# Rework of the attention prologue: pair 1 projected early into its own banks and staging buffers, double-buffered early maxima, and new head-spread semaphore accounting

A Trainium2 kernel in raw Bass, reviewed for correctness before it was run.

## The reference

~~~python
import numpy as np
import jax
import jax.numpy as jnp
def _softmax(x, axis=-1):
    return jax.nn.softmax(x, axis=axis)
def _gelu(x):
    return jax.nn.gelu(x, approximate=True)
def _silu(x):
    return jax.nn.silu(x)
def _sigmoid(x):
    return jax.nn.sigmoid(x)
def _layernorm(x, axis=-1, eps=1e-05):
    m = jnp.mean(x, axis=axis, keepdims=True)
    v = jnp.var(x, axis=axis, keepdims=True)
    return (x - m) / jnp.sqrt(v + eps)
def _scatter_add(tgt, idx, src, axis=0):
    return tgt.at[idx].add(src)
def _segment_sum(src, seg, n):
    return jax.ops.segment_sum(src, seg, n)
kernel_name = 'mk_seq_postln_d1_jaxref_r8_cdbf9e'
def setup_inputs(seed: int=0):
    np.random.seed(seed)
    _w = jnp.asarray
    def _L0_attn_setup():
        import jax, jax.numpy as jnp
        import numpy as np
        N_HEADS = 16
        HEAD_DIM = 64
        DIM = 128
        BATCH = 2
        SEQ = 256
        key = jax.random.key(seed)
        ks = jax.random.split(key, 6)
        hd = N_HEADS * HEAD_DIM
        scale_in = 1.0 / np.sqrt(DIM)
        scale_out = 1.0 / np.sqrt(hd)
        return {'x': jax.random.normal(ks[0], (BATCH, SEQ, DIM), dtype=jnp.float32), 'Wq': jax.random.normal(ks[1], (DIM, hd), dtype=jnp.float32) * scale_in, 'Wk': jax.random.normal(ks[2], (DIM, hd), dtype=jnp.float32) * scale_in, 'Wv': jax.random.normal(ks[3], (DIM, hd), dtype=jnp.float32) * scale_in, 'Wo': jax.random.normal(ks[4], (hd, DIM), dtype=jnp.float32) * scale_out, 'bo': jnp.zeros((DIM,), dtype=jnp.float32)}
    _L0_attn_in = _L0_attn_setup()
    def _L0_ffn_setup():
        import jax, jax.numpy as jnp
        import numpy as np
        TOP_K = 2
        key = jax.random.key(seed)
        k1, k2, k3, k4 = jax.random.split(key, 4)
        B, S, H, F, E = (2, 256, 128, 352, 8)
        hidden_states = jax.random.normal(k1, (B, S, H), dtype=jnp.float32)
        wqkv = jax.random.normal(k2, (3 * E, H), dtype=jnp.float32) * 0.02
        w1 = jax.random.normal(k3, (E, 2 * F, H), dtype=jnp.float32) * 0.02
        w2 = jax.random.normal(k4, (E, H, F), dtype=jnp.float32) * 0.02
        return {'hidden_states': hidden_states, 'wqkv': wqkv, 'w1': w1, 'w2': w2}
    _L0_ffn_in = _L0_ffn_setup()
    _d = {'L0_attn_x': _L0_attn_in['x'], 'L0_attn_Wq': _L0_attn_in['Wq'], 'L0_attn_Wk': _L0_attn_in['Wk'], 'L0_attn_Wv': _L0_attn_in['Wv'], 'L0_attn_Wo': _L0_attn_in['Wo'], 'L0_attn_bo': _L0_attn_in['bo'], 'L0_ffn_wqkv': _L0_ffn_in['wqkv'], 'L0_ffn_w1': _L0_ffn_in['w1'], 'L0_ffn_w2': _L0_ffn_in['w2']}
    _x0 = _d['L0_attn_x']
    _d['L0_attn_x'] = jax.random.normal(jax.random.fold_in(jax.random.key(seed), 1), (2, 1024, 128), dtype=_x0.dtype)
    del _x0
    return _d
def reference(L0_attn_x, L0_attn_Wq, L0_attn_Wk, L0_attn_Wv, L0_attn_Wo, L0_attn_bo, L0_ffn_wqkv, L0_ffn_w1, L0_ffn_w2):
    def _L0_attn_ref(x, Wq, Wk, Wv, Wo, bo):
        import jax, jax.numpy as jnp
        import numpy as np
        N_HEADS = 16
        HEAD_DIM = 64
        DIM = 128
        BATCH = 2
        SEQ = 256
        b, s, _ = x.shape
        q = (x @ Wq).reshape(b, s, N_HEADS, HEAD_DIM)
        k = (x @ Wk).reshape(b, s, N_HEADS, HEAD_DIM)
        v = (x @ Wv).reshape(b, s, N_HEADS, HEAD_DIM)
        dot = jnp.einsum('bihd,bkhd->bhik', q, k)
        w = jax.nn.softmax(dot / jnp.sqrt(jnp.float32(HEAD_DIM)), axis=-1)
        a = jnp.einsum('bhij,bjhd->bihd', w, v)
        a = a.reshape(b, s, N_HEADS * HEAD_DIM)
        return a @ Wo + bo
    def _L0_ffn_ref(hidden_states, wqkv, w1, w2):
        import jax, jax.numpy as jnp
        import numpy as np
        TOP_K = 2
        b, s, h = hidden_states.shape
        E = w1.shape[0]
        mixed = hidden_states @ wqkv.T
        q, k, v = jnp.split(mixed, 3, axis=-1)
        q = q.astype(jnp.float32)
        k = k.astype(jnp.float32)
        v = v.astype(jnp.float32)
        attn = jax.nn.softmax(q[..., :, None] * k[..., None, :], axis=-1)
        logits = jnp.einsum('bsej,bsj->bse', attn, v).reshape(-1, E)
        top_logits, idx = jax.lax.top_k(logits, TOP_K)
        scores = jax.nn.softmax(top_logits.astype(jnp.float32), axis=-1).astype(hidden_states.dtype)
        N = b * s
        x = hidden_states.reshape(N, h)
        token_ids = jnp.repeat(jnp.arange(N), TOP_K)
        expert_ids = idx.reshape(-1)
        x_rep = x[token_ids]
        out = jnp.zeros_like(x_rep)
        for e in range(E):
            h1 = x_rep @ w1[e].T
            a, g = jnp.split(h1, 2, axis=-1)
            he = jax.nn.silu(a) * g @ w2[e].T
            out = out + jnp.where((expert_ids == e)[:, None], he, jnp.zeros((), out.dtype))
        out = out * scores.reshape(-1, 1)
        combined = out.reshape(N, TOP_K, h).sum(axis=1)
        return combined.reshape(b, s, h)
    x = L0_attn_x
    x = _layernorm(x + _L0_attn_ref(x, L0_attn_Wq, L0_attn_Wk, L0_attn_Wv, L0_attn_Wo, L0_attn_bo), axis=-1)
    x = _layernorm(x + _L0_ffn_ref(x, L0_ffn_wqkv, L0_ffn_w1, L0_ffn_w2), axis=-1)
    return x
_drawn_inputs = setup_inputs
def setup_inputs(seed=0):
    import zlib
    import numpy as np
    out = dict(_drawn_inputs(seed))
    spreads = {'L0_attn_bo': (0.0, 0.1)}
    factors = {'L0_ffn_wqkv': 8.0, 'L0_ffn_w1': 8.0, 'L0_ffn_w2': 8.0}
    for name, (base, spread) in spreads.items():
        noise = np.random.default_rng([zlib.crc32(name.encode()), seed]).standard_normal(out[name].shape)
        drawn = base * np.exp(spread * noise) if base else spread * noise
        out[name] = jnp.asarray(drawn.astype(out[name].dtype))
    for name, factor in factors.items():
        out[name] = (out[name] * factor).astype(out[name].dtype)
    return out
~~~

## The kernel before

This version passed the check below.

Parts that the change does not touch are left out, as marked.

~~~python
from contextlib import ExitStack
import concourse.bass as bass
from concourse import mybir
ALU = mybir.AluOpType
ACT = mybir.ActivationFunctionType
AX = mybir.AxisListType
F32 = mybir.dt.float32
F32R = mybir.dt.float32r
F16 = mybir.dt.float16
I32 = mybir.dt.int32
P = 128
B, S, D = 2, 1024, 128
H, HD = 16, 64
E, F = 8, 352
T = B * S // P
TB = S // P
PAIRS = B * H // 2
VW = 2 * HD + 1
EPS = 1e-5
SCALE = HD ** -0.5
EXP_BIAS = 4.0
V_TOP = 32768.0
QK_TOP = 4096.0
XW_TOP = 16384.0
MAX_UNIT = 32768.0
QK_UNIT = QK_TOP / (D * XW_TOP * XW_TOP)
V_UNIT = V_TOP / (D * XW_TOP * XW_TOP)
CH = 8
PCH = 2 * CH
HALF = PAIRS // 2
LEAD_S = 3
LEAD_M = 14
PRO_MISC = 9
P1_TILE = 8
PRO_V = T
JOBS = {0: ("values", 0), 1: ("maxima", 1), 2: ("project", 0), 4: ("project", 1), 6: ("project", 2), 8: ("project", 3),
        10: ("maxima", 0), 11: ("turn", 0), 12: ("add", 0), 13: ("turn", 1), 14: ("add", 1), 15: ("values", 1)}
def jobs_of(pp):
    def has(kind, k):
        if kind == "project":
            return pp + 2 < PAIRS
        if kind == "maxima":
            return k == 1 or pp + 1 < PAIRS
        if kind == "values":
            return pp < 12 if k else pp in (1, 3, 5, 7)
        return pp > 0
    left = [(slot, kind, k) for slot, (kind, k) in JOBS.items() if has(kind, k)]
    return {slot: (kind, k, number) for number, (slot, kind, k) in enumerate(left)}
def first_job(pp):
    return PRO_MISC + sum(len(jobs_of(i)) for i in range(pp))
def projected(pp):
    return first_job(pp) + 1 + max(number for kind, _, number in jobs_of(pp).values() if kind == "project")
def value_tile(j):
    batch, j = divmod(j, 2 * TB)
    h, i = divmod(j, TB)
    return batch * TB + i, h
F_CHUNKS = [(0, 128), (128, 128), (256, 96)]
def attention(nc, io, mem):
    with ExitStack() as ctx:
        sb = lambda name, shape, dt: ctx.enter_context(nc.sbuf_tensor(name, shape, dt))
        sem = lambda name: ctx.enter_context(nc.semaphore(name))
# ... lines 62 to 77 left out
        k_hl = sb("k_hl", [P, 2, 2, S], F16)
        k_h1 = sb("k_h1", [P, 2, 2, S], F16)
        v = sb("v", [P, T, H, VW], F16)
        mx = sb("mx", [P, 2, TB], F32)
        negm = sb("negm", [TB, 2, P], F16)
        p32 = sb("p32", [P, 4, 1024], F32)
        ph = sb("ph", [P, 4, 1024], F16)
        pl = sb("pl", [P, 4, 1024], F16)
        rec = sb("rec", [P, 4], F32)
        aoT = sb("aoT", [P, 4, P], F32)
        sps = ctx.enter_context(nc.psum_tensor("sps", [P, 2, 1024], F32))
        mps = ctx.enter_context(nc.psum_tensor("mps", [P, 1024], F32))
        ops = ctx.enter_context(nc.psum_tensor("ops", [P, 512], F32))
        misc = ctx.enter_context(nc.psum_tensor("misc", [P, 512], F32))
        O = ops[:, 0:4 * (HD + 1)].rearrange("p (q c) -> p q c", c=HD + 1)
        xT = p32[:, 0:2, :].rearrange("p n c -> p (n c)")
        v32 = p32[:, 2:4, :].rearrange("p n (h c) -> p (n h) c", h=2)
        w32 = pl[:, 2:4, :].rearrange("p n c -> p (n c)").bitcast(F32)
        w_raw = [ph[:, 0:2, :].rearrange("p n c -> p (n c)").bitcast(F32),
                 ph[:, 2:4, :].rearrange("p n c -> p (n c)").bitcast(F32),
                 pl[:, 0:2, :].rearrange("p n c -> p (n c)").bitcast(F32)]
        p_banks = [misc[:], ops[:], mps[:, 0:512], mps[:, 512:1024]]
        s_x, s_xT, s_bo = sem("s_x"), sem("s_xT"), sem("s_bo")
        s_w = [sem("s_wq"), sem("s_wk"), sem("s_wv")]
        s_top, s_alltop, s_bound = sem("s_top"), sem("s_alltop"), sem("s_bound")
        s_wvlo, s_wv32 = sem("s_wvlo"), sem("s_wv32")
        s_zero, s_ident, s_ones, s_xbo = sem("s_zero"), sem("s_ident"), sem("s_ones"), sem("s_xbo")
        s_v32, s_scaled = sem("s_v32"), sem("s_scaled")
        s_vps, s_vhi, s_vlo = sem("s_vps"), sem("s_vhi"), sem("s_vlo")
        s_wo, s_negm = sem("s_wo"), sem("s_negm")
        s_head = [sem("s_head0"), sem("s_head1")]
        s_scores, s_maxmm, s_misc, s_pv = sem("s_scores"), sem("s_maxmm"), sem("s_misc"), sem("s_pv")
        s_exp, s_hi = sem("s_exp"), sem("s_hi")
        s_mx, s_used, s_oevac = sem("s_mx"), sem("s_used"), sem("s_oevac")
        s_whi, s_wlo, s_xhi, s_xlo = sem("s_whi"), sem("s_wlo"), sem("s_xhi"), sem("s_xlo")
        s_rec, s_init, s_subp, s_pad = sem("s_rec"), sem("s_init"), sem("s_subp"), sem("s_pad")
        block = ctx.enter_context(nc.Block())
        @block.sync
        def _(sp):
            def spread_head(par, a):
                r = slice(HD * a, HD * a + HD)
                for dst, src in ((q_hh[0:HD, par, a, :], hi[r, 0, :]), (q_hh[HD:P, par, a, :], hi[r, 0, :]),
                                 (q_lm[0:HD, par, a, :], lo[r, 0, :]), (k_hl[0:HD, par, a, :], hi[r, 1, :]),
                                 (k_hl[HD:P, par, a, :], lo[r, 1, :]), (k_h1[0:HD, par, a, :], hi[r, 1, :])):
                    sp.dma_start(dst, src).then_inc(s_head[a], 16)
            sp.dma_start(w_raw[0], io["Wq"]).then_inc(s_w[0], 16)
            sp.dma_start(xT, io["xT"]).then_inc(s_xT, 16)
            sp.dma_start(w_raw[1], io["Wk"]).then_inc(s_w[1], 16)
            sp.dma_start(w_raw[2], io["Wv"]).then_inc(s_w[2], 16)
            sp.dma_start(mem["y"][:], io["x"].rearrange("b (t p) d -> p (b t) d", p=P)).then_inc(s_x, 16)
            sp.dma_start(bo[:], io["bo"].rearrange("(a d) -> a d", a=1).broadcast_to([P, D])).then_inc(s_bo, 16)
            sp.wait_ge(s_used, 4)
            spread_head(0, 0)
            spread_head(0, 1)
            sp.wait_ge(s_used, 8)
            for a in range(2):
                sp.wait_ge(s_head[a], 96)
                spread_head(1, a)
            for pp in range(PAIRS):
                par = pp % 2
                wo_row = pp % HALF * P
                if pp:
                    sp.wait_ge(s_misc, first_job(pp))
                    sp.wait_ge(s_wo, 16 * pp)
                sp.dma_start(mem["wo"][:, par, :], io["Wo"][wo_row:wo_row + P, :]).then_inc(s_wo, 16)
                if pp + 2 < PAIRS:
                    sp.wait_ge(s_used, projected(pp))
                    for a in range(2):
                        sp.wait_ge(s_scores, PCH * pp + CH * (a + 1))
                        sp.wait_ge(s_head[a], 96 * pp + 192)
                        spread_head(par, a)
                if pp == 1:
                    sp.wait_ge(s_pad, 2)
                    sp.dma_start(io["sorted"].rearrange("(n p) c -> p n c", p=P),
                                 mem["pad"][:].unsqueeze(1).broadcast_to([P, NB, ROW])).then_inc(mem["s_padded"], 16)
            for a in range(2):
                sp.wait_ge(s_head[a], 96 * PAIRS)
            sp.wait_ge(s_wo, 16 * PAIRS)
        @block.tensor
        def _(pe):
            def scores(pp, a, c, n):
                par = pp % 2
                half, kk = divmod(c, CH // 2)
                q = slice(half * 512, half * 512 + 512)
                if c == 0:
                    pe.wait_ge(s_head[a], 96 * pp + 96)
                    pe.wait_ge(s_negm, 16 * (2 * pp + a) + 16)
                buf = c % 2
                if n >= 2:
                    pe.wait_ge(s_exp, n - 1)
                for kt in range(2):
                    k = slice((2 * kk + kt) * P, (2 * kk + kt + 1) * P)
                    out = sps[:, buf, kt * 512:(kt + 1) * 512]
                    nc.tensor.matmul(out, k_hl[:, par, a, k], q_hh[:, par, a, q], start=True, stop=False)
                    mm = nc.tensor.matmul(out, k_h1[0:HD + 1, par, a, k], q_lm[0:HD + 1, par, a, q],
                                          start=False, stop=True)
                mm.then_inc(s_scores, 1)
            def maxima(item):
                pp, i = divmod(item, PCH)
                a, qt = divmod(i, TB)
                par = pp % 2
                if qt == 0:
                    pe.wait_ge(s_head[a], 96 * pp + 96)
                if item:
                    pe.wait_ge(s_mx, item)
                for kh in range(2):
                    mm = nc.tensor.matmul(mps[:, kh * 512:(kh + 1) * 512], q_hh[:, par, a, qt * P:(qt + 1) * P],
                                          k_hl[:, par, a, kh * 512:(kh + 1) * 512], start=True, stop=True)
                mm.then_inc(s_maxmm, 1)
            def three_products(out, a, b):
                a_hi, a_lo = a
                b_hi, b_lo = b
                nc.tensor.matmul(out, a_hi, b_hi, start=True, stop=False)
                nc.tensor.matmul(out, a_hi, b_lo, start=False, stop=False)
                return nc.tensor.matmul(out, a_lo, b_hi, start=False, stop=True)
            def values_of(j, out):
                t, h = value_tile(j)
                x, w = slice(t * P, (t + 1) * P), slice(h * 512, (h + 1) * 512)
                return three_products(out, (xT_hi[:, x], xT_lo[:, x]), (w_hi[:, 2, w], w_lo[:, 2, w]))
            def early_values(j):
                if j >= 4:
                    pe.wait_ge(s_v32, j - 3)
                values_of(j, sps[:, j // 2 % 2, j % 2 * 512:(j % 2 + 1) * 512]).then_inc(s_vps, 1)
            def project(pp, k, out):
                batch, it = divmod(pp, HALF)
                x = slice(batch * S + k % 2 * 512, batch * S + k % 2 * 512 + 512)
                w = slice(it * P, (it + 1) * P)
                return three_products(out, (w_hi[:, k // 2, w], w_lo[:, k // 2, w]), (xT_hi[:, x], xT_lo[:, x]))
            def turn_maxima(a, job, items):
                pe.wait_ge(s_mx, items)
                pe.wait_ge(s_used, job)
                nc.tensor.transpose(misc[0:TB, 0:P], mx[:, a, :], mem["ident"][:]).then_inc(s_misc, 1)
            def turn_output(par, half, job, units):
                pe.wait_ge(s_oevac, units)
                pe.wait_ge(s_used, job)
                for q in range(4):
                    mm = nc.tensor.transpose(misc[:, q * P:(q + 1) * P], mem["ao"][:, par, 4 * half + q, :],
                                             mem["ident"][:])
                mm.then_inc(s_misc, 1)
            def project_output(par, job, loads):
                pe.wait_ge(s_wo, loads)
                pe.wait_ge(s_used, job)
                for q in range(4):
                    mm = nc.tensor.matmul(misc[:, q * P:(q + 1) * P], aoT[:, q, :], mem["wo"][:, par, :],
                                          start=True, stop=True)
                mm.then_inc(s_misc, 1)
            def values(pp, a, c, n):
                batch, it = divmod(pp, HALF)
                half, kk = divmod(c, CH // 2)
                pe.wait_ge(s_subp, n + 1)
                if n == 0:
                    pe.wait_ge(s_vlo, PRO_V)
                if kk == 0 and n:
                    pe.wait_ge(s_oevac, 4 * pp + 2 * a + half)
                buf = c % 4
                for kt in range(2):
                    vt = v[:, batch * TB + 2 * kk + kt, 2 * it + a, :]
                    for q in range(4):
# ... lines 236 to 238 left out
                        nc.tensor.matmul(O[:, q, 0:HD], ph[:, buf, w], vt[:, HD + 1:VW],
                                         start=False, stop=False, skip_group_check=True)
                        mm = nc.tensor.matmul(O[:, q, :], pl[:, buf, w], vt[:, 0:HD + 1], start=False,
                                              stop=(kk == CH // 2 - 1 and kt == 1 and q == 3), skip_group_check=True)
                mm.then_inc(s_pv, 1)
            pe.wait_ge(s_xhi, 1)
            pe.wait_ge(s_xlo, 1)
            for k in range(4):
                if k % 2 == 0:
                    pe.wait_ge(s_whi, k // 2 + 1)
                    pe.wait_ge(s_wlo, k // 2 + 1)
                project(0, k, p_banks[k]).then_inc(s_misc, 1)
            pe.wait_ge(s_whi, 3)
            pe.wait_ge(s_wvlo, 1)
            for t in range(PRO_V + 2):
                if t < PRO_V:
                    early_values(t)
                if P1_TILE <= t < P1_TILE + 4:
                    pe.wait_ge(s_used, 4 + t - P1_TILE)
                    project(1, t - P1_TILE, misc[:]).then_inc(s_misc, 1)
                if t == PRO_V + 2 - LEAD_M:
                    pe.wait_ge(s_used, 4)
                    pe.wait_ge(s_ident, 1)
                if t >= PRO_V + 2 - LEAD_M:
                    item = t - (PRO_V + 2 - LEAD_M)
                    maxima(item)
                    if item == TB:
                        turn_maxima(0, PRO_MISC - 1, TB)
            pe.wait_ge(s_v32, PRO_V)
            pe.wait_ge(s_init, 1)
            for n in range(LEAD_S):
                scores(0, 0, n, n)
            pe.wait_ge(s_xlo, 2)
            value = PRO_V
            for pp in range(PAIRS):
                par = pp % 2
                jobs, job = jobs_of(pp), first_job(pp)
                for s in range(PCH):
                    n = PCH * pp + s
                    if n + LEAD_S < PAIRS * PCH:
                        ahead, t = divmod(n + LEAD_S, PCH)
                        scores(ahead, t // CH, t % CH, n + LEAD_S)
                    values(pp, s // CH, s % CH, n)
                    if n + LEAD_M < PAIRS * PCH:
                        maxima(n + LEAD_M)
                    if s in jobs:
                        kind, k, number = jobs[s]
                        j = job + number
                        if kind == "turn":
                            turn_output(1 - par, k, j, 4 * pp)
                        if kind == "add":
                            project_output(1 - par, j, 16 * pp)
                        if kind == "maxima":
                            turn_maxima(k, j, PCH * pp + (16 if k else 24))
                        if kind == "project":
                            pe.wait_ge(s_used, j)
                            project(pp + 2, k, misc[:]).then_inc(s_misc, 1)
                        if kind == "values":
                            pe.wait_ge(s_used, j)
                            values_of(value, misc[:]).then_inc(s_misc, 1)
                            value += 1
        @block.scalar
        def _(act):
            def exps(n):
                act.wait_ge(s_scores, n + 1)
                nc.scalar.activation(p32[:, n % 4, :], sps[:, n % 2, :], ACT.Exp, bias=EXP_BIAS, scale=escale[:, 0:1])
                nc.scalar.activation(ph[:, n % 4, :], sps[:, n % 2, :], ACT.Exp, bias=EXP_BIAS,
                                     scale=escale[:, 0:1]).then_inc(s_exp, 1)
            def send_max(par, a, jobs, sent):
                act.wait_ge(s_used, jobs)
                if sent:
                    act.wait_ge(s_negm, sent)
                act.dma_start(q_lm[HD:HD + 1, par, a, :], negm[:, a, :]).then_inc(s_negm, 16)
            def round_piece(k, job, spread, src=misc[:]):
                if spread is not None and k == 0:
                    for a in range(2):
                        act.wait_ge(s_head[a], spread)
                act.wait_ge(s_misc, job + 1)
                nc.scalar.activation(hi[:, k // 2, k % 2 * 512:(k % 2 + 1) * 512], src, ACT.Copy,
                                     scale=QK_UNIT).then_inc(s_hi, 1)
            def take_turned(job):
                act.wait_ge(s_misc, job + 1)
                nc.scalar.activation(aoT[:].rearrange("p q t -> p (q t)"), misc[:], ACT.Copy,
                                     scale=vinv[:, 0:1]).then_inc(s_used, 1)
            def value_rows(j):
                t, h = value_tile(j)
                return v[:, t, h * H // 2:(h + 1) * H // 2, 0:HD]
            def early_high_values(j):
                act.wait_ge(s_vps, j + 1)
# ... lines 328 to 330 left out
                nc.scalar.activation(value_rows(j), src.rearrange("p (h c) -> p h c", c=HD), ACT.Copy,
                                     scale=V_UNIT).then_inc(s_vhi, 1)
                nc.scalar.activation(v32[:, j % 4, :], src, ACT.Copy, scale=V_UNIT).then_inc(s_v32, 1)
            def high_values(j, job):
                act.wait_ge(s_misc, job + 1)
                nc.scalar.activation(value_rows(j), misc[:].rearrange("p (h c) -> p h c", c=HD), ACT.Copy,
                                     scale=V_UNIT).then_inc(s_vhi, 1)
            def high_weights(k):
                nc.scalar.activation(w_hi[:, k, :], w_raw[k], ACT.Copy, scale=scales[:, k + 1:k + 2]).then_inc(s_whi, 1)
            act.wait_ge(s_bound, 2)
            nc.scalar.activation(xT_hi[:, 0:S], xT[:, 0:S], ACT.Copy, scale=scales[:, 0:1]).then_inc(s_xhi, 1)
            high_weights(0)
            high_weights(1)
            high_weights(2)
            for k in range(4):
                round_piece(k, k, None, p_banks[k])
            for t in range(PRO_V):
                early_high_values(t)
                if P1_TILE <= t < P1_TILE + 4:
                    round_piece(t - P1_TILE, 4 + t - P1_TILE, 96)
                if t == PRO_V - 2:
                    send_max(0, 0, PRO_MISC, None)
                if t == 1:
                    nc.scalar.activation(xT_hi[:, S:], xT[:, S:], ACT.Copy, scale=scales[:, 0:1]).then_inc(s_xhi, 1)
            act.wait_ge(s_xlo, 2)
            act.wait_ge(s_wvlo, 1)
            act.wait_ge(s_vlo, PRO_V)
            act.wait_ge(s_scaled, 2)
            for n in range(LEAD_S):
                exps(n)
            value = PRO_V
            for pp in range(PAIRS):
                par = pp % 2
                jobs, job = jobs_of(pp), first_job(pp)
                for s in range(PCH):
                    kind, k, number = jobs.get(s - 1, (None, 0, 0))
                    if kind == "maxima":
                        send_max(par if k else 1 - par, k, job + number + 1, 32 * pp + (16 if k else 32))
                    if PCH * pp + s + LEAD_S < PAIRS * PCH:
                        exps(PCH * pp + s + LEAD_S)
                    kind, k, number = jobs.get(s, (None, 0, 0))
                    if kind == "project":
                        round_piece(k, job + number, 96 * pp + 192)
                    if kind == "turn":
                        take_turned(job + number)
                    if kind == "values":
                        high_values(value, job + number)
                        value += 1
            act.wait_ge(s_negm, 16 * 2 * PAIRS)
        @block.gpsimd
        def _(pool):
            def low_parts(n):
                pool.wait_ge(s_exp, n + 1)
                nc.gpsimd.tensor_tensor(pl[:, n % 4, :], p32[:, n % 4, :], ph[:, n % 4, :],
                                        ALU.subtract).then_inc(s_subp, 1)
            nc.gpsimd.memset(mem["ident"][:], 0.0).then_inc(s_zero, 1)
# ... lines 387 to 392 left out
            pool.wait_ge(s_pad, 2)
            nc.gpsimd.memset(k_h1[HD:HD + 1], MAX_UNIT).then_inc(s_init, 1)
            pool.wait_ge(s_init, 1)
            pool.wait_ge(s_top, 4)
            nc.gpsimd.partition_all_reduce(alltops[:], tops[:], P, bass.bass_isa.ReduceOp.max).then_inc(s_alltop, 1)
            def early_low_values(j):
                t, h = value_tile(j)
                rows = v[:, t, h * H // 2:(h + 1) * H // 2, :]
                pool.wait_ge(s_v32, j + 1)
                nc.gpsimd.tensor_tensor(rows[:, :, HD + 1:VW], v32[:, j % 4, :].rearrange("p (h c) -> p h c", c=HD),
                                        rows[:, :, 0:HD], ALU.subtract).then_inc(s_vlo, 1)
            pool.wait_ge(s_bound, 2)
            pool.wait_ge(s_w[2], 16)
            nc.gpsimd.tensor_scalar(w32[:], w_raw[2], scales[:, 3:4], None, ALU.mult).then_inc(s_wv32, 1)
            pool.wait_ge(s_whi, 3)
            pool.wait_ge(s_wv32, 1)
# ... lines 409 to 413 left out
            nc.gpsimd.tensor_tensor(mem["y"][:], mem["y"][:], bo[:].unsqueeze(1).broadcast_to([P, T, D]),
                                    ALU.add).then_inc(s_xbo, 1)
            for n in range(PAIRS * PCH):
                low_parts(n)
        @block.vector
        def _(dve):
            def reduce_max(item):
                pp, i = divmod(item, PCH)
                dve.wait_ge(s_maxmm, item + 1)
                nc.vector.tensor_reduce(mx[:, i // TB, i % TB:i % TB + 1], mps[:], AX.X, ALU.max).then_inc(s_mx, 1)
            def low_values(j):
                t, h = value_tile(j)
                rows = v[:, t, h * H // 2:(h + 1) * H // 2, :]
                dve.wait_ge(s_vhi, j + 1)
                nc.vector.scalar_tensor_tensor(
                    out=rows[:, :, HD + 1:VW], in0=misc[:].rearrange("p (h c) -> p h c", c=HD), scalar=V_UNIT,
                    in1=rows[:, :, 0:HD], op0=ALU.mult, op1=ALU.subtract)\
                    .then_inc(s_used, 1)
            def rest_of_piece(k, pieces, src=misc[:]):
                dve.wait_ge(s_hi, pieces)
                cols = slice(k % 2 * 512, (k % 2 + 1) * 512)
                nc.vector.scalar_tensor_tensor(out=lo[:, k // 2, cols], in0=src, scalar=QK_UNIT,
                                               in1=hi[:, k // 2, cols], op0=ALU.mult,
                                               op1=ALU.subtract).then_inc(s_used, 1)
            def negate_maxima(a, job, sent):
                if sent is not None:
                    dve.wait_ge(s_negm, sent)
                dve.wait_ge(s_misc, job + 1)
                nc.vector.tensor_scalar(negm[:, a, :], misc[0:TB, 0:P], -1.0 / MAX_UNIT, None,
                                        ALU.mult).then_inc(s_used, 1)
            def add_output(pp, half, job):
                dve.wait_ge(s_misc, job + 1)
                tiles = slice(pp // HALF * TB + 4 * half, pp // HALF * TB + 4 * half + 4)
                y = mem["y"][:, tiles, :]
                nc.vector.tensor_tensor(y, misc[:].rearrange("p (q d) -> p q d", q=4), y, ALU.add).then_inc(s_used, 1)
            def normalise(par, a, half, unit):
                dve.wait_ge(s_pv, 4 * unit + 4)
                nc.vector.reciprocal(rec[:], O[:, :, HD]).then_inc(s_rec, 1)
                dve.wait_ge(s_rec, unit + 1)
                nc.vector.tensor_tensor(mem["ao"][:, par, 4 * half:4 * half + 4, a * HD:(a + 1) * HD], O[:, :, 0:HD],
                                        rec[:].unsqueeze(2).broadcast_to([P, 4, HD]),
                                        ALU.mult).then_inc(s_oevac, 1)
            def low_inputs(batch):
                x = slice(batch * S, (batch + 1) * S)
                dve.wait_ge(s_xhi, batch + 1)
                nc.vector.scalar_tensor_tensor(out=xT_lo[:, x], in0=xT[:, x], scalar=scales[:, 0:1], in1=xT_hi[:, x],
                                               op0=ALU.mult, op1=ALU.subtract).then_inc(s_xlo, 1)
            def low_weights(k):
                dve.wait_ge(s_whi, k + 1)
                nc.vector.scalar_tensor_tensor(out=w_lo[:, k, :], in0=w_raw[k], scalar=scales[:, k + 1:k + 2],
                                               in1=w_hi[:, k, :], op0=ALU.mult, op1=ALU.subtract).then_inc(s_wlo, 1)
            nc.vector.memset(v[:, :, :, HD:HD + 1].rearrange("p t h o -> p (t h) o"), 1.0).then_inc(s_ones, 1)
            for column, loaded, part in ((1, s_w[0], w_raw[0]), (0, s_xT, xT), (2, s_w[1], w_raw[1]), (3, s_w[2], w_raw[2])):
                dve.wait_ge(loaded, 16)
# ... lines 468 to 470 left out
            dve.wait_ge(s_alltop, 1)
            nc.vector.tensor_scalar(bound[:], alltops[:], 1.0 / XW_TOP, 1e-30, ALU.mult, ALU.max).then_inc(s_bound, 1)
            dve.wait_ge(s_bound, 1)
            nc.vector.reciprocal(scales[:], bound[:]).then_inc(s_bound, 1)
            dve.wait_ge(s_bound, 2)
            low_inputs(0)
            low_weights(0)
            low_weights(1)
            for k in range(4):
                rest_of_piece(k, k + 1, p_banks[k])
            nc.vector.tensor_scalar(qk_bound[:], bound[:, 1:3], bound[:, 0:1], 1.0 / QK_UNIT, ALU.mult,
                                    ALU.mult).then_inc(s_scaled, 1)
            nc.vector.tensor_scalar(vinv[:], bound[:, 3:4], bound[:, 0:1], 1.0 / V_UNIT, ALU.mult, ALU.mult)
            dve.wait_ge(s_scaled, 1)
            nc.vector.scalar_tensor_tensor(out=escale[:], in0=qk_bound[:, 0:1], scalar=SCALE, in1=qk_bound[:, 1:2],
                                           op0=ALU.mult, op1=ALU.mult).then_inc(s_scaled, 1)
            for t in range(PRO_V + 2):
                if t == 2:
                    low_inputs(1)
                if P1_TILE <= t < P1_TILE + 4:
                    rest_of_piece(t - P1_TILE, 5 + t - P1_TILE)
                if t >= PRO_V + 2 - LEAD_M:
                    item = t - (PRO_V + 2 - LEAD_M)
                    reduce_max(item)
                    if item == TB:
                        negate_maxima(0, PRO_MISC - 1, None)
            dve.wait_ge(s_xbo, 1)
            value = PRO_V
            late = (None, 0, 0)
            for pp in range(PAIRS):
                par = pp % 2
                jobs, job = jobs_of(pp), first_job(pp)
                for s in range(PCH):
                    n = PCH * pp + s
                    if s in (4, 8, 12):
                        u = s // 4 - 1
# ... lines 507 to 525 left out
                normalise(par, 1, 1, 4 * pp + 3)
def norm_statistics(nc, k, src, stats, mv, s_var, then):
    tiles = range(4 * k, 4 * k + 4)
    for t in tiles:
# ... lines 530 to 542 left out
def norm_root(nc, act, k, n, mv, rstd, s_var, s_root):
    act.wait_ge(s_var, n + 1)
    nc.scalar.activation(rstd[:, 4 * k:4 * k + 4], mv[:, 4 * k:4 * k + 4, 1], ACT.Sqrt).then_inc(s_root, 1)
def norm_apply(nc, act, k, n, src, rstd, shift, s_shifted, s_normed):
    act.wait_ge(s_shifted, n + 1)
    for t in range(4 * k, 4 * k + 4):
        nc.scalar.activation(src[:, t, :], src[:, t, :], ACT.Identity, bias=shift[:, t:t + 1],
                             scale=rstd[:, t:t + 1]).then_inc(s_normed, 1)
NB = 2 * T + E - 1
ROW = D + 2
NOWHERE = 1 << 20
def mixture(nc, io, mem):
    GROUPS = T // 4
    XB = 6
    YB = 4
    with ExitStack() as ctx:
        sb = lambda name, shape, dt: ctx.enter_context(nc.sbuf_tensor(name, shape, dt))
        sem = lambda name: ctx.enter_context(nc.semaphore(name))
# ... lines 561 to 605 left out
        bank = ctx.enter_context(nc.psum_tensor("bank", [P, 8, 512], F32))
# ... lines 607 to 652 left out
        def _(pe):
# ... lines 654 to 658 left out
            for half in range(2):
                pe.wait_ge(s_aoT, half + 1)
                for q in range(4):
                    mm = nc.tensor.matmul(bank[:, 3 + half, q * D:(q + 1) * D], aoT[:, half, q * P:(q + 1) * P],
                                          mem["wo"][:, 1, :], start=True, stop=True)
                mm.then_inc(s_wout, 1)
            def turn(k):
                if k >= 2:
# ... lines 667 to 671 left out
            def mix(k):
# ... lines 673 to 677 left out
                if (k + 1) % (TB // 4) == 0:
                    mm.then_inc(s_mixmm, 1)
            turn(0)
            turn(1)
# ... lines 682 to 694 left out
            def turn_block(i):
                pe.wait_ge(s_xb[i % XB], 16 * (i // XB) + 16)
                if i >= 2:
                    pe.wait_ge(s_xlo, i - 1)
                nc.tensor.transpose(x_of(i), xb[:, i % XB, 0:D], mem["ident"][:]).then_inc(s_xt, 1)
            def hidden(i, owner_of):
                pe.wait_ge(s_xlo, i + 1)
                if i >= 2:
                    pe.wait_ge(s_he, i - 1)
                for out, o in ((a_of(i), 0), (g_of(i), F)):
# ... lines 705 to 708 left out
                    mm = nc.tensor.matmul(out, x_lo[:, i % 2, :], w_hi, start=False, stop=True)
                mm.then_inc(s_h, 1)
            def turn_hidden(i):
                pe.wait_ge(s_he, i + 1)
# ... lines 713 to 717 left out
            def down(i, owner_of):
# ... lines 719 to 721 left out
                for c, (off, n) in enumerate(F_CHUNKS):
                    w = w2[0:n, bass.ds(owner_of, 1), c, :].rearrange("p e d -> p (e d)")
                    mm = nc.tensor.matmul(y_bank, heT[0:n, i % 2, c * P:(c + 1) * P], w, start=(c == 0),
                                          stop=(c == len(F_CHUNKS) - 1))
                mm.then_inc(s_ymm, 1)
            pe.wait_ge(s_owner, 1)
            turn_block(0)
# ... lines 729 to 742 left out
        def _(act):
# ... lines 744 to 746 left out
            for half in range(2):
                act.wait_ge(s_ao, half + 1)
                nc.scalar.activation(aoT[:, half, :], bank[:, half, :], ACT.Copy,
                                     scale=mem["vinv"][:, 0:1]).then_inc(s_aoT, 1)
            norm_root(nc, act, 0, 0, mv, rstd, s_var, s_root)
            for k in range(GROUPS):
# ... lines 753 to 757 left out
            def take_mixed(b):
                act.wait_ge(s_mixmm, b + 1)
                nc.scalar.copy(mixed[:, b * TB:(b + 1) * TB, :].rearrange("p t c -> p (t c)"),
                               mps[b]).then_inc(s_mixed, 1)
            def exp_products(b, n):
                act.wait_ge(s_shift, n)
# ... lines 764 to 779 left out
            def take_block(i):
                act.wait_ge(s_xt, i + 1)
                if i >= 2:
                    act.wait_ge(s_h, i - 1)
                nc.scalar.copy(x_hi[:, i % 2, :], x_of(i)).then_inc(s_xhi, 1)
            def silus(i):
                act.wait_ge(s_h, i + 1)
# ... lines 787 to 789 left out
            def weigh(i):
# ... lines 791 to 793 left out
                nc.scalar.activation(yb[:, i % YB, :], y_bank, ACT.Copy,
                                     scale=xb[:, i % XB, D + 1:D + 2]).then_inc(s_yb, 1)
            take_block(0)
            take_block(1)
# ... lines 798 to 810 left out
        def _(pool):
# ... lines 812 to 838 left out
            for t in range(T):
                for slot in range(2):
                    nc.gpsimd.indirect_dma_start(io["sorted"][:, :], bass.IndirectOffsetOnAxis(where_i[:, slot, t:t + 1], 0),
                                                 rows[:, slot, t, :], None).then_inc(s_sent, 16)
            for k in range(YB):
                pool.wait_ge(s_yout[k], 16 * len(range(k, NB, YB)))
# ... lines 845 to 849 left out
        def _(dve):
# ... lines 851 to 921 left out
            def places():
# ... lines 923 to 938 left out
                then(nc.vector.tensor_reduce(owner[:], passed[:], AX.X, ALU.add))
                nc.vector.tensor_scalar(owner_i[:], owner[:], float(E - 1), None, ALU.min).then_inc(s_owner, 1)
            gate_products(0)
            gate_logits(0, 1)
# ... lines 943 to 952 left out
            def split_block(i):
                dve.wait_ge(s_xhi, i + 1)
                nc.vector.tensor_tensor(x_lo[:, i % 2, :], x_of(i), x_hi[:, i % 2, :], ALU.subtract).then_inc(s_xlo, 1)
            def gated(i):
# ... lines 957 to 986 left out
def bass_transformer_layer_moe(nc, x, xT, Wq, Wk, Wv, Wo, bo, wqkvT, w1T, w2T, out):
    io = dict(x=x, xT=xT, Wq=Wq, Wk=Wk, Wv=Wv, Wo=Wo, bo=bo, wqkvT=wqkvT, w1T=w1T, w2T=w2T, out=out)
    io["sorted"] = nc.dram_tensor("sorted", [NB * P, ROW], F32, kind="Internal").ap()
    io["returned"] = nc.dram_tensor("returned", [NB * P, D], F32, kind="Internal").ap()
    with ExitStack() as ctx:
        sb = lambda name, shape, dt: ctx.enter_context(nc.sbuf_tensor(name, shape, dt))
        mem = {
            "pad": sb("pad", [P, ROW], F32),
            "s_padded": ctx.enter_context(nc.semaphore("s_padded")),
# ... lines 996 to 1003 left out
def kernel(L0_attn_x, L0_attn_Wq, L0_attn_Wk, L0_attn_Wv, L0_attn_Wo, L0_attn_bo, L0_ffn_wqkv, L0_ffn_w1, L0_ffn_w2):
# ... lines 1005 to 1018 left out
    for name, a in ins.items():
        a = np.ascontiguousarray(a)
        arrays[f"in_{name}"] = a
        args.append(nc.dram_tensor(f"in_{name}", a.shape, mybir.dt.from_np(a.dtype), kind="ExternalInput").ap())
    args.append(nc.dram_tensor("out_0", (B, S, D), F32, kind="ExternalOutput").ap())
# ... lines 1024 to 1027 left out
~~~

## The change

The change shortens the serial start of the attention phase. Pair 1's projections run straight after pair 0's, into the four `sps` banks, and are split into `hi1`/`lo1`, which reuse the SBUF of the raw Wq and Wk. The first 14 row-maximum products alternate between `mps` and the joined `ops`/`misc` banks, so TensorE can fill one while VectorE reduces the other. The four copies that head 0 of pair 0 needs first move to a semaphore of their own, `s_first`, and `spreads(a, pairs)` corrects the `s_head` counts for them.

~~~diff
--- before.py
+++ after.py
@@ -30,10 +30,10 @@
 HALF = PAIRS // 2
 LEAD_S = 3
 LEAD_M = 14
 PRO_MISC = 9
-P1_TILE = 8
 PRO_V = T
+assert LEAD_M + 2 == PRO_V
 JOBS = {0: ("values", 0), 1: ("maxima", 1), 2: ("project", 0), 4: ("project", 1), 6: ("project", 2), 8: ("project", 3),
         10: ("maxima", 0), 11: ("turn", 0), 12: ("add", 0), 13: ("turn", 1), 14: ("add", 1), 15: ("values", 1)}
 def jobs_of(pp):
     def has(kind, k):
@@ -49,8 +49,10 @@
 def first_job(pp):
     return PRO_MISC + sum(len(jobs_of(i)) for i in range(pp))
 def projected(pp):
     return first_job(pp) + 1 + max(number for kind, _, number in jobs_of(pp).values() if kind == "project")
+def spreads(a, pairs):
+    return 96 * pairs - (64 if a == 0 else 0)
 def value_tile(j):
     batch, j = divmod(j, 2 * TB)
     h, i = divmod(j, TB)
     return batch * TB + i, h
@@ -86,36 +88,39 @@
         rec = sb("rec", [P, 4], F32)
         aoT = sb("aoT", [P, 4, P], F32)
         sps = ctx.enter_context(nc.psum_tensor("sps", [P, 2, 1024], F32))
         mps = ctx.enter_context(nc.psum_tensor("mps", [P, 1024], F32))
-        ops = ctx.enter_context(nc.psum_tensor("ops", [P, 512], F32))
-        misc = ctx.enter_context(nc.psum_tensor("misc", [P, 512], F32))
+        pair_bank = ctx.enter_context(nc.psum_tensor("pair_bank", [P, 2, 512], F32))
+        ops, misc = pair_bank[:, 0, :], pair_bank[:, 1, :]
+        early_mps = [mps[:], pair_bank[:].rearrange("p n c -> p (n c)")]
         O = ops[:, 0:4 * (HD + 1)].rearrange("p (q c) -> p q c", c=HD + 1)
         xT = p32[:, 0:2, :].rearrange("p n c -> p (n c)")
         v32 = p32[:, 2:4, :].rearrange("p n (h c) -> p (n h) c", h=2)
         w32 = pl[:, 2:4, :].rearrange("p n c -> p (n c)").bitcast(F32)
         w_raw = [ph[:, 0:2, :].rearrange("p n c -> p (n c)").bitcast(F32),
                  ph[:, 2:4, :].rearrange("p n c -> p (n c)").bitcast(F32),
                  pl[:, 0:2, :].rearrange("p n c -> p (n c)").bitcast(F32)]
         p_banks = [misc[:], ops[:], mps[:, 0:512], mps[:, 512:1024]]
+        p1_banks = [sps[:, k // 2, k % 2 * 512:(k % 2 + 1) * 512] for k in range(4)]
+        hi1, lo1 = ph[:, 0:2, :], ph[:, 2:4, :]
         s_x, s_xT, s_bo = sem("s_x"), sem("s_xT"), sem("s_bo")
         s_w = [sem("s_wq"), sem("s_wk"), sem("s_wv")]
         s_top, s_alltop, s_bound = sem("s_top"), sem("s_alltop"), sem("s_bound")
         s_wvlo, s_wv32 = sem("s_wvlo"), sem("s_wv32")
         s_zero, s_ident, s_ones, s_xbo = sem("s_zero"), sem("s_ident"), sem("s_ones"), sem("s_xbo")
         s_v32, s_scaled = sem("s_v32"), sem("s_scaled")
         s_vps, s_vhi, s_vlo = sem("s_vps"), sem("s_vhi"), sem("s_vlo")
         s_wo, s_negm = sem("s_wo"), sem("s_negm")
-        s_head = [sem("s_head0"), sem("s_head1")]
+        s_head, s_first = [sem("s_head0"), sem("s_head1")], sem("s_first")
         s_scores, s_maxmm, s_misc, s_pv = sem("s_scores"), sem("s_maxmm"), sem("s_misc"), sem("s_pv")
         s_exp, s_hi = sem("s_exp"), sem("s_hi")
         s_mx, s_used, s_oevac = sem("s_mx"), sem("s_used"), sem("s_oevac")
         s_whi, s_wlo, s_xhi, s_xlo = sem("s_whi"), sem("s_wlo"), sem("s_xhi"), sem("s_xlo")
         s_rec, s_init, s_subp, s_pad = sem("s_rec"), sem("s_init"), sem("s_subp"), sem("s_pad")
         block = ctx.enter_context(nc.Block())
         @block.sync
         def _(sp):
-            def spread_head(par, a):
+            def spread_head(par, a, hi=hi, lo=lo):
                 r = slice(HD * a, HD * a + HD)
                 for dst, src in ((q_hh[0:HD, par, a, :], hi[r, 0, :]), (q_hh[HD:P, par, a, :], hi[r, 0, :]),
                                  (q_lm[0:HD, par, a, :], lo[r, 0, :]), (k_hl[0:HD, par, a, :], hi[r, 1, :]),
                                  (k_hl[HD:P, par, a, :], lo[r, 1, :]), (k_h1[0:HD, par, a, :], hi[r, 1, :])):
@@ -125,15 +130,18 @@
             sp.dma_start(w_raw[1], io["Wk"]).then_inc(s_w[1], 16)
             sp.dma_start(w_raw[2], io["Wv"]).then_inc(s_w[2], 16)
             sp.dma_start(mem["y"][:], io["x"].rearrange("b (t p) d -> p (b t) d", p=P)).then_inc(s_x, 16)
             sp.dma_start(bo[:], io["bo"].rearrange("(a d) -> a d", a=1).broadcast_to([P, D])).then_inc(s_bo, 16)
+            sp.wait_ge(s_used, 2)
+            sp.dma_start(q_hh[0:HD, 0, 0, :], hi[0:HD, 0, :]).then_inc(s_first, 16)
+            sp.dma_start(q_hh[HD:P, 0, 0, :], hi[0:HD, 0, :]).then_inc(s_first, 16)
             sp.wait_ge(s_used, 4)
-            spread_head(0, 0)
+            sp.dma_start(q_lm[0:HD, 0, 0, :], lo[0:HD, 0, :]).then_inc(s_head[0], 16)
+            sp.dma_start(k_h1[0:HD, 0, 0, :], hi[0:HD, 1, :]).then_inc(s_head[0], 16)
             spread_head(0, 1)
             sp.wait_ge(s_used, 8)
             for a in range(2):
-                sp.wait_ge(s_head[a], 96)
-                spread_head(1, a)
+                spread_head(1, a, hi1, lo1)
             for pp in range(PAIRS):
                 par = pp % 2
                 wo_row = pp % HALF * P
                 if pp:
@@ -143,25 +151,25 @@
                 if pp + 2 < PAIRS:
                     sp.wait_ge(s_used, projected(pp))
                     for a in range(2):
                         sp.wait_ge(s_scores, PCH * pp + CH * (a + 1))
-                        sp.wait_ge(s_head[a], 96 * pp + 192)
+                        sp.wait_ge(s_head[a], spreads(a, pp + 2))
                         spread_head(par, a)
                 if pp == 1:
                     sp.wait_ge(s_pad, 2)
                     sp.dma_start(io["sorted"].rearrange("(n p) c -> p n c", p=P),
                                  mem["pad"][:].unsqueeze(1).broadcast_to([P, NB, ROW])).then_inc(mem["s_padded"], 16)
             for a in range(2):
-                sp.wait_ge(s_head[a], 96 * PAIRS)
+                sp.wait_ge(s_head[a], spreads(a, PAIRS))
             sp.wait_ge(s_wo, 16 * PAIRS)
         @block.tensor
         def _(pe):
             def scores(pp, a, c, n):
                 par = pp % 2
                 half, kk = divmod(c, CH // 2)
                 q = slice(half * 512, half * 512 + 512)
                 if c == 0:
-                    pe.wait_ge(s_head[a], 96 * pp + 96)
+                    pe.wait_ge(s_head[a], spreads(a, pp + 1))
                     pe.wait_ge(s_negm, 16 * (2 * pp + a) + 16)
                 buf = c % 2
                 if n >= 2:
                     pe.wait_ge(s_exp, n - 1)
@@ -175,14 +183,20 @@
             def maxima(item):
                 pp, i = divmod(item, PCH)
                 a, qt = divmod(i, TB)
                 par = pp % 2
-                if qt == 0:
-                    pe.wait_ge(s_head[a], 96 * pp + 96)
-                if item:
+                early = item < LEAD_M
+                if qt == 0 and item == 0:
+                    pe.wait_ge(s_first, 64)
+                if qt == 0 and item:
+                    pe.wait_ge(s_head[a], spreads(a, pp + 1))
+                if early and item >= 2:
+                    pe.wait_ge(s_mx, item - 1)
+                if not early:
                     pe.wait_ge(s_mx, item)
+                out = early_mps[item % 2] if early else mps[:]
                 for kh in range(2):
-                    mm = nc.tensor.matmul(mps[:, kh * 512:(kh + 1) * 512], q_hh[:, par, a, qt * P:(qt + 1) * P],
+                    mm = nc.tensor.matmul(out[:, kh * 512:(kh + 1) * 512], q_hh[:, par, a, qt * P:(qt + 1) * P],
                                           k_hl[:, par, a, kh * 512:(kh + 1) * 512], start=True, stop=True)
                 mm.then_inc(s_maxmm, 1)
             def three_products(out, a, b):
                 a_hi, a_lo = a
@@ -196,8 +210,10 @@
                 return three_products(out, (xT_hi[:, x], xT_lo[:, x]), (w_hi[:, 2, w], w_lo[:, 2, w]))
             def early_values(j):
                 if j >= 4:
                     pe.wait_ge(s_v32, j - 3)
+                else:
+                    pe.wait_ge(s_used, 5 + j)
                 values_of(j, sps[:, j // 2 % 2, j % 2 * 512:(j % 2 + 1) * 512]).then_inc(s_vps, 1)
             def project(pp, k, out):
                 batch, it = divmod(pp, HALF)
                 x = slice(batch * S + k % 2 * 512, batch * S + k % 2 * 512 + 512)
@@ -247,41 +263,40 @@
                 if k % 2 == 0:
                     pe.wait_ge(s_whi, k // 2 + 1)
                     pe.wait_ge(s_wlo, k // 2 + 1)
                 project(0, k, p_banks[k]).then_inc(s_misc, 1)
+            for k in range(4):
+                project(1, k, p1_banks[k]).then_inc(s_misc, 1)
             pe.wait_ge(s_whi, 3)
             pe.wait_ge(s_wvlo, 1)
-            for t in range(PRO_V + 2):
-                if t < PRO_V:
-                    early_values(t)
-                if P1_TILE <= t < P1_TILE + 4:
-                    pe.wait_ge(s_used, 4 + t - P1_TILE)
-                    project(1, t - P1_TILE, misc[:]).then_inc(s_misc, 1)
-                if t == PRO_V + 2 - LEAD_M:
-                    pe.wait_ge(s_used, 4)
+            early_values(0)
+            early_values(1)
+            pe.wait_ge(s_used, 4)
+            for t in range(LEAD_M):
+                if t == TB + 1:
+                    pe.wait_ge(s_used, PRO_MISC)
+                maxima(t)
+                if t == TB:
                     pe.wait_ge(s_ident, 1)
-                if t >= PRO_V + 2 - LEAD_M:
-                    item = t - (PRO_V + 2 - LEAD_M)
-                    maxima(item)
-                    if item == TB:
-                        turn_maxima(0, PRO_MISC - 1, TB)
-            pe.wait_ge(s_v32, PRO_V)
+                    turn_maxima(0, PRO_MISC - 1, TB)
+                early_values(t + 2)
             pe.wait_ge(s_init, 1)
             for n in range(LEAD_S):
+                pe.wait_ge(s_v32, PRO_V - 2 if n == 0 else PRO_V)
                 scores(0, 0, n, n)
             pe.wait_ge(s_xlo, 2)
             value = PRO_V
             for pp in range(PAIRS):
                 par = pp % 2
                 jobs, job = jobs_of(pp), first_job(pp)
                 for s in range(PCH):
                     n = PCH * pp + s
+                    if n + LEAD_M < PAIRS * PCH:
+                        maxima(n + LEAD_M)
                     if n + LEAD_S < PAIRS * PCH:
                         ahead, t = divmod(n + LEAD_S, PCH)
                         scores(ahead, t // CH, t % CH, n + LEAD_S)
                     values(pp, s // CH, s % CH, n)
-                    if n + LEAD_M < PAIRS * PCH:
-                        maxima(n + LEAD_M)
                     if s in jobs:
                         kind, k, number = jobs[s]
                         j = job + number
                         if kind == "turn":
@@ -308,12 +323,12 @@
                 act.wait_ge(s_used, jobs)
                 if sent:
                     act.wait_ge(s_negm, sent)
                 act.dma_start(q_lm[HD:HD + 1, par, a, :], negm[:, a, :]).then_inc(s_negm, 16)
-            def round_piece(k, job, spread, src=misc[:]):
-                if spread is not None and k == 0:
+            def round_piece(k, job, pairs, src=misc[:], hi=hi):
+                if pairs and k == 0:
                     for a in range(2):
-                        act.wait_ge(s_head[a], spread)
+                        act.wait_ge(s_head[a], spreads(a, pairs))
                 act.wait_ge(s_misc, job + 1)
                 nc.scalar.activation(hi[:, k // 2, k % 2 * 512:(k % 2 + 1) * 512], src, ACT.Copy,
                                      scale=QK_UNIT).then_inc(s_hi, 1)
             def take_turned(job):
@@ -342,17 +357,21 @@
             high_weights(0)
             high_weights(1)
             high_weights(2)
             for k in range(4):
-                round_piece(k, k, None, p_banks[k])
+                round_piece(k, k, 0, p_banks[k])
+            act.wait_ge(s_used, 4)
+            act.dma_start(k_hl[0:HD, 0, 0, :], hi[0:HD, 1, :]).then_inc(s_first, 16)
+            act.dma_start(k_hl[HD:P, 0, 0, :], lo[0:HD, 1, :]).then_inc(s_first, 16)
+            for k in range(4):
+                round_piece(k, 4 + k, 0, p1_banks[k], hi1)
+            nc.scalar.activation(xT_hi[:, S:], xT[:, S:], ACT.Copy, scale=scales[:, 0:1]).then_inc(s_xhi, 1)
             for t in range(PRO_V):
                 early_high_values(t)
-                if P1_TILE <= t < P1_TILE + 4:
-                    round_piece(t - P1_TILE, 4 + t - P1_TILE, 96)
-                if t == PRO_V - 2:
+                if t == TB + 2:
                     send_max(0, 0, PRO_MISC, None)
-                if t == 1:
-                    nc.scalar.activation(xT_hi[:, S:], xT[:, S:], ACT.Copy, scale=scales[:, 0:1]).then_inc(s_xhi, 1)
+            for a in range(2):
+                act.wait_ge(s_head[a], spreads(a, 2))
             act.wait_ge(s_xlo, 2)
             act.wait_ge(s_wvlo, 1)
             act.wait_ge(s_vlo, PRO_V)
             act.wait_ge(s_scaled, 2)
@@ -369,9 +388,9 @@
                     if PCH * pp + s + LEAD_S < PAIRS * PCH:
                         exps(PCH * pp + s + LEAD_S)
                     kind, k, number = jobs.get(s, (None, 0, 0))
                     if kind == "project":
-                        round_piece(k, job + number, 96 * pp + 192)
+                        round_piece(k, job + number, pp + 2)
                     if kind == "turn":
                         take_turned(job + number)
                     if kind == "values":
                         high_values(value, job + number)
@@ -419,18 +438,19 @@
         def _(dve):
             def reduce_max(item):
                 pp, i = divmod(item, PCH)
                 dve.wait_ge(s_maxmm, item + 1)
-                nc.vector.tensor_reduce(mx[:, i // TB, i % TB:i % TB + 1], mps[:], AX.X, ALU.max).then_inc(s_mx, 1)
+                src = early_mps[item % 2] if item < LEAD_M else mps[:]
+                nc.vector.tensor_reduce(mx[:, i // TB, i % TB:i % TB + 1], src, AX.X, ALU.max).then_inc(s_mx, 1)
             def low_values(j):
                 t, h = value_tile(j)
                 rows = v[:, t, h * H // 2:(h + 1) * H // 2, :]
                 dve.wait_ge(s_vhi, j + 1)
                 nc.vector.scalar_tensor_tensor(
                     out=rows[:, :, HD + 1:VW], in0=misc[:].rearrange("p (h c) -> p h c", c=HD), scalar=V_UNIT,
                     in1=rows[:, :, 0:HD], op0=ALU.mult, op1=ALU.subtract)\
                     .then_inc(s_used, 1)
-            def rest_of_piece(k, pieces, src=misc[:]):
+            def rest_of_piece(k, pieces, src=misc[:], hi=hi, lo=lo):
                 dve.wait_ge(s_hi, pieces)
                 cols = slice(k % 2 * 512, (k % 2 + 1) * 512)
                 nc.vector.scalar_tensor_tensor(out=lo[:, k // 2, cols], in0=src, scalar=QK_UNIT,
                                                in1=hi[:, k // 2, cols], op0=ALU.mult,
@@ -483,18 +503,15 @@
             nc.vector.tensor_scalar(vinv[:], bound[:, 3:4], bound[:, 0:1], 1.0 / V_UNIT, ALU.mult, ALU.mult)
             dve.wait_ge(s_scaled, 1)
             nc.vector.scalar_tensor_tensor(out=escale[:], in0=qk_bound[:, 0:1], scalar=SCALE, in1=qk_bound[:, 1:2],
                                            op0=ALU.mult, op1=ALU.mult).then_inc(s_scaled, 1)
-            for t in range(PRO_V + 2):
-                if t == 2:
-                    low_inputs(1)
-                if P1_TILE <= t < P1_TILE + 4:
-                    rest_of_piece(t - P1_TILE, 5 + t - P1_TILE)
-                if t >= PRO_V + 2 - LEAD_M:
-                    item = t - (PRO_V + 2 - LEAD_M)
-                    reduce_max(item)
-                    if item == TB:
-                        negate_maxima(0, PRO_MISC - 1, None)
+            for k in range(4):
+                rest_of_piece(k, 5 + k, p1_banks[k], hi1, lo1)
+            for t in range(LEAD_M):
+                if t == TB:
+                    negate_maxima(0, PRO_MISC - 1, None)
+                reduce_max(t)
+            low_inputs(1)
             dve.wait_ge(s_xbo, 1)
             value = PRO_V
             late = (None, 0, 0)
             for pp in range(PAIRS):
~~~

## The check

The check is the build for the chip, then a run in the instruction-level simulator with its race detector on. The run must end, and the outputs must be finite and agree with the reference within bounds. The ways it can end:

A. it passes
B. a data race: two accesses to the same memory (SBUF, PSUM or DRAM) that nothing orders, a PSUM bank conflict among them
C. a semaphore race: a wait that different increments can meet, or an increment or clear that is not ordered with a wait and can change what the wait sees
D. deadlock or hang: instructions wait on each other for ever, whether the build finds the cycle, the simulator stops, or the run times out
E. NaN or inf turns up in an output or on the way
F. wrong values: finite, but they differ from the reference by more than the check allows
G. a read of memory that was never written or still holds another tile's data, or an access out of bounds
H. the build refuses the kernel: no space, an operand or instruction that the hardware rules do not allow, or a check of the builder such as low-precision accumulation
I. the chip stops the program with an error

## The review, before the run

**PSUM, `sps`.** `project(1, k, p1_banks[k])` is the first use of these banks. ACT reads each after `s_misc` 5+k and DVE after `s_hi` 5+k. `early_values(0..3)` waits `s_used` 5..8, so each bank has been read before it is overwritten. From j = 4 the wait `s_v32 >= j-3` covers reuse. `scores` n=0 needs tiles 12 and 13 read (`s_v32` 14), and n=1 needs 16. Safe.

**PSUM, `mps`/`pair_bank`.** `s_used` 4 frees the pair 0 projection banks. Item t waits `s_mx >= t-1`, so item t-2 is reduced. The turn at t=8 writes `misc` after `s_mx` 8. Item 9 rewrites `misc` only after `s_used` 9, the negate. In the main loop `maxima(14)` now comes first and waits `s_mx` 14, so `values(0)` cannot touch `ops` while item 13 is being reduced. Safe, and there are still eight banks.

**SBUF aliases.** `hi1` covers `w_raw[0]` and `lo1` covers `w_raw[1]`. Their last readers are `high_weights` and `low_weights`. PE waits `s_whi` 2 and `s_wlo` 2 before its projections, so `s_misc` 5 orders ACT's write. DVE itself waited `s_whi` 2. The exps overwrite `ph` only after ACT waits `spreads(a, 2)`, which is 128 and 192, every spread issued so far. Safe.

**`hi`/`lo` reuse.** The first rewrite, in pair 0's project job, follows those totals. It also follows an `s_misc` value that PE raises after its `s_first` 64 wait. All four `s_first` copies are therefore covered.

**Job counts.** `s_misc` goes 4 + 4 + 1 = 9. `s_used` goes 4 + 4 + 1 = 9 = `PRO_MISC`. `s_hi` reaches 8.

**Deadlock.** DVE negates at t=8 before `reduce_max(8)`, while PE turns after `maxima(8)`, which of DVE's reductions needs only `s_mx` 7. ACT's `send_max` after tile 10 needs `s_used` 9, and tile 10 is issued after the turn. `low_inputs(1)` follows item 13 and depends on nothing later. Moving `maxima` to the head of each slot needs only the previous slot's reduction. No cycle.

**Shapes and numerics.** `misc` and `ops` are now access patterns and slice as `xT` and `w32` already did. `early_values` covers 0..15, all batch 0, so the later `low_inputs(1)` is harmless. The arithmetic is unchanged.

**`s_head`, the least trusted place.** SP used to run `sp.wait_ge(s_head[a], 96)` before `spread_head(1, a)`. The new code waits `s_used` 8 and issues `spread_head(1, a, hi1, lo1)` directly. Formerly `s_used` 8 also implied the first spreads had landed, because ACT's `round_piece` waited on them; that wait is gone too. `s_used` 8 now depends only on PE, ACT and DVE work for pair 1. Nothing says pair 0's copies are complete.

The counts then become ambiguous:
- `s_head[1]`: six pair 0 copies (96) and six pair 1 copies (96) can be in flight together. PE's wait for 96 in `maxima(8)` can be met by, say, four of the first and two of the second.
- `s_head[0]`: two pair 0 copies (32) and six pair 1 copies (96). PE's wait for 32 before `scores(0, 0, 0, 0)` can be met entirely by pair 1 copies, with `q_lm` or `k_h1` of pair 0 not landed.

The Trainium skill's DMA page (DMA: Bandwidth & Descriptors) says completion is not FIFO per issuing engine, and that two DMAs in flight on one semaphore can fill each other's count. Using one SP queue is therefore no defence. The steady loop keeps its fence, `sp.wait_ge(s_head[a], spreads(a, pp + 2))`; only the prologue loses it. Simulated copies may well finish in issue order and give right values, but the waits are not tied to definite increments, and a race detector can report that.

The chance of passing rests on the detector treating one queue's copies as ordered.

A 0.27, B 0.09, C 0.56, D 0.02, E 0.01, F 0.02, G 0.01, H 0.02, I 0.00

Forecast: C

## The result

The version failed with a semaphore race.

~~~text
SemaphoreRace: PE (I-471) waits for semaphore $124 s_head1 >= 96, which can be met by SP (I-64) (incremented it to 16), SP (I-65) (incremented it to 32), SP (I-66) (incremented it to 48), SP (I-67) (incremented it to 64), SP (I-68) (incremented it to 80), SP (I-69) (incremented it to 96) and also by SP (I-77) (incremented it to 112), SP (I-78) (incremented it to 128), SP (I-79) (incremented it to 144), SP (I-80) (incremented it to 160), SP (I-81) (incremented it to 176), SP (I-82) (incremented it to 192): on hardware the wait may pass after either.
~~~

## The repair

A later version passed the same check. Against the failing version:

~~~diff
--- before.py
+++ after.py
@@ -134,18 +134,19 @@
             sp.wait_ge(s_used, 2)
             sp.dma_start(q_hh[0:HD, 0, 0, :], hi[0:HD, 0, :]).then_inc(s_first, 16)
             sp.dma_start(q_hh[HD:P, 0, 0, :], hi[0:HD, 0, :]).then_inc(s_first, 16)
             sp.wait_ge(s_used, 4)
             sp.dma_start(q_lm[0:HD, 0, 0, :], lo[0:HD, 0, :]).then_inc(s_head[0], 16)
             sp.dma_start(k_h1[0:HD, 0, 0, :], hi[0:HD, 1, :]).then_inc(s_head[0], 16)
             spread_head(0, 1)
             sp.wait_ge(s_used, 8)
             for a in range(2):
+                sp.wait_ge(s_head[a], spreads(a, 1))
                 spread_head(1, a, hi1, lo1)
             for pp in range(PAIRS):
                 par = pp % 2
                 wo_row = pp % HALF * P
                 if pp:
                     sp.wait_ge(s_misc, first_job(pp))
                     sp.wait_ge(s_wo, 16 * pp)
                 sp.dma_start(mem["wo"][:, par, :], io["Wo"][wo_row:wo_row + P, :]).then_inc(s_wo, 16)
                 if pp + 2 < PAIRS:
~~~

## Why

**The fault.** SP issues eight of pair 0's twelve head copies and all twelve of pair 1's on the same two semaphores, and nothing makes the second batch wait for the first. The failing order on SP is:

- after `sp.wait_ge(s_used, 4)`: two copies that increment `s_head[0]`, to 32 in all, then `spread_head(0, 1)`, six copies that bring `s_head[1]` to 96;
- after `sp.wait_ge(s_used, 8)`: `spread_head(1, a, hi1, lo1)` for both heads, six more copies on each semaphore.

The change deleted `sp.wait_ge(s_head[a], 96)` from that last loop. A second, indirect fence went with it. ACT used to wait for `s_head` at 96 before rounding pair 1's first piece, so a later `s_used` of 8 implied that pair 0's copies had landed. Pair 1 now goes to `hi1` and `lo1`, so ACT no longer needs that wait to protect `hi` and `lo`. The semaphore count still needed one of the two fences.

`s_used` 8 now comes only from the projection pieces of pairs 0 and 1. No head copy's completion feeds it.

**The arithmetic of the message.** Two PE waits ask for `spreads(1, 1)` = 96 on `s_head[1]`. One is in `maxima(8)` (pp 0, a 1, qt 0). The other is in `scores(0, 1, 0, 8)`, which stands later in PE's code. The message's two groups of six match SP's code order:

- I-64 to I-69 are `spread_head(0, 1)`;
- seven numbers follow, which fits the `s_used` 8 wait and the six copies of `spread_head(1, 0)`;
- I-77 to I-82 are `spread_head(1, 1)`, raising the semaphore to 192.

The second group can be in flight before PE reaches `maxima(8)`. PE itself waits `s_used` 8 in `early_values(3)`, issued in trip t = 1, and `maxima(8)` comes in trip t = 8. Twelve copies can then contribute to a wait for six. The threshold can be reached by a mixture, with some of pair 0's copies not landed.

`s_head[0]` has the same shape. `scores(0, 0, 0, 0)` waits for 32, and six pair 1 copies could supply that. The message names only `s_head1`, so this half rests on the code.

**The repair.** The single added line, `sp.wait_ge(s_head[a], spreads(a, 1))`, stands before `spread_head(1, a, hi1, lo1)`. It holds pair 1's copies for head a until the count is 32 for head 0 or 96 for head 1. Those are exactly pair 0's totals on the two semaphores, so no pair 1 increment of a head's semaphore can exist until that head's total is complete. PE's waits for 32 and 96 are then met only by pair 0's copies.

This is a cure and not a silencing, because it orders the second batch after the first has landed. It restores the old fence with the new count; the old constant 96 would be wrong for head 0, whose first batch now totals 32. From pair 2 on, `sp.wait_ge(s_head[a], spreads(a, pp + 2))` already did the same work.

The repair contains no other line. The early maxima banks, the `hi1`/`lo1` aliases and `s_first` were left as they were, and that version passed.

**Not settled.** The output does not say which of the two PE waits is I-471. No run shows whether the simulated values were already wrong when the detector stopped.

## On a chip

Yes, it could do harm: the Trainium skill's DMA page says completion is not FIFO per issuing engine, and reports stale data on trn2 when two DMAs in flight shared a semaphore. By the code, `maxima(8)` could then read head 1's `q_hh` or `k_hl` before they land, and the first scores could read head 0's `q_lm` or `k_h1` too early. How often this would happen on this kernel is not run.

## The review in hindsight

The review named the cause and the right letter. The deciding step was to compare the removed `sp.wait_ge(s_head[a], 96)` with what was left and ask whether another wait still implied it: "`s_used` 8 now depends only on PE, ACT and DVE work for pair 1." It saw that ACT's wait in `round_piece` had been the second fence and was gone too.

It then put numbers to the result and named PE's wait for 96 in `maxima(8)`, one of the two waits that fit the message. It also closed off the excuse of a single SP queue with the rule on completion order.

It left 0.27 on passing, in case the detector treats one queue's copies as ordered. The message, which sets SP's own copies against each other, answers that doubt. Its `s_head[0]` case was not reported by the tool, but the repair line covers it with a count of 32.

## What to carry to other kernels

When two batches of DMAs increment one semaphore and some wait asks for the first batch's total alone, check that the second batch is issued only after a wait for that full total. Issue order on one queue does not give this, because completion is not FIFO.

When a change gives a producer fresh buffers and drops a wait as no longer needed for the data, ask whether that wait also kept the semaphore's counts apart. Where the batch size changes, the restored wait must use the new total, as 32 and 96 here.
